# A change to a kernel

A Trainium2 kernel in raw Bass for eight cores. Each change is traced through the code before it is run; then its result is given, and at the end why.

## The inputs

From the reference program:

~~~python
kernel_name = 'mk_recurrent_d1_jaxref_2048_7b313b'
~~~

The reference program's inputs, by name, type and shape, before any split over the cores:

~~~text
L0_attn_x: float32 [2, 4096, 2048]
L0_attn_Wq: float32 [2048, 2048]
L0_attn_bq: float32 [2048]
L0_attn_Wk: float32 [2048, 2048]
L0_attn_bk: float32 [2048]
L0_attn_Wv: float32 [2048, 2048]
L0_attn_bv: float32 [2048]
L0_attn_Wo: float32 [2048, 2048]
L0_attn_bo: float32 [2048]
L0_ffn_SU_ug: float32 [2048]
L0_ffn_SU_dp: float32 [8192]
L0_ffn_Wscale_ug: float32 [16384]
L0_ffn_Wscale_dp: float32 [2048]
L0_ffn_W_up: float32 [8192, 2048]
L0_ffn_W_gate: float32 [8192, 2048]
L0_ffn_W_down: float32 [2048, 8192]
~~~

## The kernel

This version passes the check below. Parts that the changes do not touch are left out, as marked.

~~~python
import math
import numpy as np
import concourse.bass as bass
import concourse.mybir as mybir
from concourse.bass_utils import run_bass_kernel_spmd
F32 = mybir.dt.float32
F16 = mybir.dt.float16
BF16 = mybir.dt.bfloat16
AF = mybir.ActivationFunctionType
ALU = mybir.AluOpType
FAR = 1e30
def alibi_slopes(n):
# ... lines 13 to 19 left out
class Cfg:
    def __init__(self, S=4096, E=2048, I=8192):
        self.S, self.E, self.I = S, E, I
        self.QG = 128
        self.H = E // 128
        self.FT = E // 128
        self.IT = I // 128
        self.TOKF = S // 4
        self.NGRP = S // self.QG
        self.NSLOT = self.NGRP // 4
# ... lines 30 to 46 stand in the diff
    h = np.array([[1.0]], dtype=np.float32)
    while h.shape[0] < n:
        h = np.block([[h, h], [h, -h]])
    return np.kron(np.eye(copies, dtype=np.float32), h).astype(np.float32)
# ... lines 51 to 55 left out
class Tick:
    def __init__(self, eng, sem):
        self.eng, self.sem, self.n = eng, sem, 0
    def after(self, ins):
        self.n += 1
        ins.then_inc(self.sem, 1)
        self.eng.wait_ge(self.sem, self.n)
def build_program(cfg):
    S, E, I, QG = cfg.S, cfg.E, cfg.I, cfg.QG
# ... lines 65 to 72 stand in the diff
    KT = S // 128
    VCH = E // 512
    NSL = S // 512
# ... lines 76 to 82 stand in the diff
    wv_d = din("wv", [VCH, 128, FT * 512])
# ... lines 84 to 90 stand in the diff
    wd_d = din("wd", [FT, 128, I])
    h128_d = din("h128", [128, 128])
    h64x2_d = din("h64x2", [128, 128])
    h16x8_d = din("h16x8", [128, 128])
    ident_d = din("ident", [128, 128])
    out_d = nc.dram_tensor("out", [E, TOKF], F32, kind="ExternalOutput").ap()
    k_dram = nc.dram_tensor("k_scr", [H, 128, S], BF16, kind="Internal").ap()
    v_dram = nc.dram_tensor("v_scr", [H, 128, KT, 130], BF16, kind="Internal").ap()
    q_dram = nc.dram_tensor("q_scr", [H, 128, TOKF], BF16, kind="Internal").ap()
    xh_dram = nc.dram_tensor("xh_scr", [128, FT, TOKF], BF16, kind="Internal").ap()
    y_dram = nc.dram_tensor("y_scr", [128, IT, TOKF], BF16, kind="Internal").ap()
    s_dram = nc.dram_tensor("s_scr", [E, TOKF], BF16, kind="Internal").ap()
    BASE0 = ((int(nc.sbuf_base) + 63) // 64) * 64
    def at(name, shape, dt, o):
        return nc.alloc_sbuf_tensor_at(name, shape, dt, offset=BASE0 + o).ap()
# ... lines 106 to 114 left out
    ident_b = cst("ident_b", [128, 128], BF16)
# ... lines 116 to 128 left out
    sd = [cst(f"sd{i}", [128, 1], F32) for i in range(2)]
# ... lines 130 to 136 left out
    rinv = cst("rinv", [128, 2], F32)
    Ob = [cst(f"Ob{i}", [128, 128], BF16) for i in range(2)]
    R0 = ((_o[0] + 63) // 64) * 64
    szA, szB, szC, szD = FT * E * 2, FT * E * 2, FT * TOKF * 2, 2 * E * 4 + 2 * E * 2
    A = R0
    B = A + szA
    Cr = B + szB
    D = Cr + szC
    TOP = D + szD
# ... lines 146 to 159 stand in the diff
    _pB += NR * 2048
    Pb = [at(f"P{i}", [128, 512], BF16, _pB + i * 1024) for i in range(NPB)]
    _pB += NPB * 1024
    PT = [at(f"PT{i}", [128, 512], BF16, _pB + i * 1024) for i in range(NPT)]
# ... lines 164 to 171 stand in the diff
    sstg = [at(f"sstg{i}", [128, 512], BF16, kst_o + 3 * TOKF * 2 + i * 1024) for i in range(2)]
    NCH = I // 128
    zs = [at("z0", [128, NCH // 2 * TOKF], BF16, A), at("z1", [128, NCH // 2 * TOKF], BF16, B)]
    xnT = [at(f"xnT{i}", [128, FT * 512], BF16, Cr + i * FT * 512 * 2) for i in range(2)]
    YQ = 4
    yin = [at(f"yin{i}", [128, YQ * TOKF], BF16, Cr + i * YQ * TOKF * 2) for i in range(4)]
    p4c = Cr
    g_st = at("g_st", [128, 2 * FH], BF16, p4c)
    ss_st = at("ss_st", [128, 2 * FH], BF16, p4c + FH * 4)
    xf_st = at("xf_st", [128, 2 * FH], F32, p4c + FH * 8)
# ... lines 182 to 190 stand in the diff
    gs_st = at("gs_st", [128, TOKF], F32, D + 3 * FT * 256)
    th_st = at("th_st", [128, TOKF], F32, D + 3 * FT * 256 + TOKF * 4)
    WDC = 16
    NWDR = 6
    wdring = [at(f"wdring{i}", [128, WDC * 128], BF16, D + (i + 3) % 6 * WDC * 256) for i in range(NWDR)]
    assert NWDR * WDC * 256 <= szD
    def zap(c, u):
        o = (c % (NCH // 2)) * TOKF + u * UCH
        return zs[c // (NCH // 2)][:, o:o + UCH]
    pb = [nc.alloc_psum_tensor(f"pb{i}", [128, 512], F32).ap() for i in range(8)]
    pt = [pb[6].bitcast(BF16), pb[7].bitcast(BF16)]
# ... lines 202 to 227 stand in the diff
        q -= QFIRST
        return range(max(0, min(NST, q * NST // QSPAN)), max(0, min(NST, (q + 1) * NST // QSPAN)))
    def tile_of_step(i):
        return min(IT - 1, (QFIRST + (i + 1) * QSPAN // NST) // 16)
    NUG = 2 * IT
# ... lines 233 to 238 left out
            return n % 2, n // 2
        return n // NPE, n % NPE
    def wd_index(eo, q):
        return 2 * q + eo if eo < 2 else eo * NPE + q
# ... lines 243 to 249 stand in the diff
    NU = NQU + len(kv)
    act_before = list(range(NQU + 1))
    for kind, _, _ in kv:
# ... lines 253 to 260 stand in the diff
        return act_before[m]
    def ev_dve(m):
        return m - act_before[m]
    def v_end(s):
        return NQU + kv.index(("v", s, NVS - 1)) + 1
    def sub_before(m):
        if m == 0:
# ... lines 268 to 290 stand in the diff
            sp.wait_ge(sem["h1ev"], k + 1)
            sp.dma_start(xh_dram[:, ft, u * 512:u * 512 + 512],
                         vst[k % 6 // 2][:, u * 512:u * 512 + 512]).then_inc(sem["xs%d" % (k % 6)], 16)
        def load_k(h):
            sp.dma_start(kh[h % 2][:], k_dram[h, :, :]).then_inc(sem["kh%d" % (h % 2)], 16)
# ... lines 296 to 302 stand in the diff
                    sp.wait_ge(sem["ks%d" % r], 16 * len(range(r, ev_act(NU), 4)))
                for r in range(6):
                    sp.wait_ge(sem["xs%d" % r], 16 * len(range(r, 2 * FT, 6)))
                sp.dma_start(xhin.rearrange("p (c t) -> p c t", c=FT),
# ... lines 307 to 310 left out
            v = ev_dve(m)
            if ev_dve(m + 1) == v:
                if NQU <= m < NQU + FT:
                    first_x_out(2 * (m - NQU))
# ... lines 315 to 321 stand in the diff
                    sp.wait_ge(sem["evV"], v + 1)
                    sp.dma_start(v_dram[4 * vch:4 * vch + 4, :, b0:b0 + 2, :].rearrange("h p b d -> p h (b d)"),
                                 vst[v // 2 % 3].rearrange("p (h n) -> p h n", h=4),
# ... lines 325 to 352 stand in the diff
            src = y_dram.rearrange("p i t -> (p i) t")[g * YQ * 128:(g + 1) * YQ * 128, :]
            sp.dma_start(yin[g % 4].rearrange("p (c t) -> p c t", c=YQ),
                         src.rearrange("(c r) t -> r c t", r=128)).then_inc(sem["yl%d" % (g % 4)], 16)
        for gc in range(NOUT):
            eo, ps, par = gc // 2, gc % 2, gc % 2
            sp.wait_ge(sem["comb"], gc + 1)
            sp.dma_start(out_d[eo * 128:(eo + 1) * 128, ps * FH:(ps + 1) * FH],
                         res_st[:, par * FH:(par + 1) * FH]).then_inc(sem["out%d" % par], 16)
        sp.wait_ge(sem["out0"], 16 * (NOUT // 2))
        sp.wait_ge(sem["out1"], 16 * (NOUT // 2))
    @blk.gpsimd
# ... lines 364 to 386 stand in the diff
                    gp.wait_ge(sem["xs%d" % r], 16 * len(range(r, 2 * FT, 6)))
                for r in range(3):
                    ones = gp.memset(vst[r].rearrange("p (n d) -> p n d", d=130)[:, :, 128:130], 1.0)
# ... lines 390 to 398 stand in the diff
        def load_tile(n):
            src = wo_d[n - NUG] if n >= NUG else (wg_d if n % 2 == 0 else wup_d)[n // 2]
            gp.dma_start(wring[n % 3][:], src).then_inc(sem["wu%d" % (n % 3)], 16)
        for n in range(3):
            load_tile(n)
        gp.wait_ge(sem["unit"], NU)
        gp.dma_start(tails[:], tails_d[:]).then_inc(sem["table"], 16)
        gp.dma_start(ramp[:], ramp_d[:]).then_inc(sem["table"], 16)
        for n in range(3, NTILE):
            if n - 3 < NUG:
                gp.wait_ge(sem["ugmm"], 2 * (n - 2))
            else:
                gp.wait_ge(sem["womm"], 2 * (n - 2 - NUG))
            load_tile(n)
        gp.wait_ge(sem["u"], 2 * IT)
        gp.wait_ge(sem["h2mm"], 2 * IT)
        for n in range(NP):
            eo, q = wd_piece(n)
            slot = n % NWDR
            if n == 3:
                gp.wait_ge(sem["womm"], 2 * FT)
# ... lines 420 to 424 left out
    def tensor_program(pe):
        pe.wait_ge(sem["idn"], 16)
        def transposes(n):
            pe.wait_ge(sem["xn"], n + 1)
            for half in range(2):
                if n >= 1:
                    pe.wait_ge(sem["tev"], 2 * (n - 1) + half + 1)
                for b in range(8):
                    ft = half * 8 + b
                    ins = pe.transpose(pt[half][:, b * 128:(b + 1) * 128], xn[n % 2][:, ft * 128:(ft + 1) * 128],
                                       ident_b[:])
                ins.then_inc(sem["tr"], 1)
# ... lines 437 to 441 left out
                    pe.wait_ge(sem["evV"], ev_dve(m - 3))
        def first_x(k):
            ft, u = k // 2, k % 2
            pe.wait_ge(sem["hsu"], 1)
# ... lines 446 to 452 stand in the diff
            if k == 0:
                pe.wait_ge(sem["xhl"], 16)
                pe.wait_ge(sem["h1ev"], 2 * FT)
            if k >= 4:
# ... lines 457 to 459 left out
        for m in range(NU):
            for n in sub_before(m):
                transposes(n)
            bank_free(m)
            bank = pb[m % 4]
# ... lines 465 to 481 stand in the diff
                for ft in range(FT):
# ... lines 483 to 489 stand in the diff
                    o = (vch * FT + ft) * 512
                    ins = pe.matmul(bank[:, 0:512], xs[:, ft * 512 + r * 128:ft * 512 + r * 128 + 128],
                                    wv_b[:, o:o + 512], start=(ft == 0), stop=(ft == FT - 1))
            ins.then_inc(sem["unit"], 1)
# ... lines 494 to 500 left out
        pe.wait_ge(sem["evA"], ev_act(NU))
        pe.wait_ge(sem["evV"], ev_dve(NU))
        pe.wait_ge(sem["xhev"], 2 * FT)
        def scores(i):
            h, j, c = chunks[i]
            hp = h % 2
            if j == 0:
                pe.wait_ge(sem["kh%d" % hp], 16 * (h // 2 + 1))
# ... lines 509 to 547 stand in the diff
            pe.wait_ge(sem["u"], 2 * it + u + 1)
            if u == 1:
                pe.wait_ge(sem["gsd"], min(2 * IT, 2 * it + 3))
            pe.matmul(pb[1 - u][:, 0:UCH], h128_b[:], ur[it % 2][:, u * UCH:(u + 1) * UCH],
                      start=True, stop=True).then_inc(sem["h2mm"], 1)
        for it in range(IT):
            for part in range(4):
                n, u = 2 * it + part // 2, part % 2
                bank = (0, 2, 1, 2)[part]
                if part % 2 == 0:
                    pe.wait_ge(sem["wu%d" % (n % 3)], 16 * (n // 3 + 1))
                if part == 0 and it >= 2:
                    pe.wait_ge(sem["h2ev"], 2 * it - 2)
                if part == 1 and it >= 1:
                    pe.wait_ge(sem["u"], 2 * it)
                if part == 2 and it >= 1:
                    pe.wait_ge(sem["h2ev"], 2 * it - 1)
                if part == 3:
                    pe.wait_ge(sem["gsd"], 2 * it + 2)
                for quarter in range(4):
                    for ft in range(4 * quarter, 4 * quarter + 4):
                        ins = pe.matmul(pb[bank][:, 0:UCH], wring[n % 3][:, ft * 128:ft * 128 + 128],
                                        xh[:, ft * TOKF + u * UCH:ft * TOKF + u * UCH + UCH],
                                        start=(ft == 0), stop=(ft == FT - 1))
                    if quarter == 3:
                        ins.then_inc(sem["ugmm"], 1)
                    for i in steps_at(16 * it + 4 * part + quarter):
# ... lines 575 to 582 stand in the diff
                pe.wait_ge(sem["wu%d" % (n % 3)], 16 * (n // 3 + 1))
            if w >= 3:
                pe.wait_ge(sem["woev"], w - 2)
            for ein in range(H):
                ins = pe.matmul(pb[3 + w % 3][:, 0:512], wring[n % 3][:, ein * 128:ein * 128 + 128],
                                OT_sb[:, ein * TOKF + u * 512:ein * TOKF + u * 512 + 512],
                                start=(ein == 0), stop=(ein == H - 1))
            ins.then_inc(sem["womm"], 1)
            if w < 2:
                if w == 0:
                    pe.wait_ge(sem["u"], 2 * IT)
                if w == 1:
                    pe.wait_ge(sem["h2ev"], 2 * IT - 2)
# ... lines 596 to 602 left out
                pe.wait_ge(sem["h2ev"], 2 * IT)
# ... lines 604 to 610 left out
        def down(eo, c, bank):
# ... lines 612 to 616 left out
            for u in range(UPC):
                ins = pe.matmul(pb[bank + u][:, 0:UCH], w, zap(c, u), start=(c == 0), stop=(c == NCH - 1))
            if c % WDC == WDC - 1:
                ins.then_inc(sem["dnmm"], 1)
# ... lines 621 to 628 left out
        for eo in range(2, FT):
            bank = 2 * (eo % 4)
            if eo >= 4:
                pe.wait_ge(sem["gs"], 2 * (eo - 3))
            for c in range(NCH):
                down(eo, c, bank)
    @blk.vector
    def vector_program(dv):
# ... lines 637 to 643 stand in the diff
            dv.bn_aggr(mv[par][:], bnst[par][:]).then_inc(sem["agg"], 1)
        def normalise(n):
            par = n % 2
            dv.wait_ge(sem["sd"], n + 1)
            own.after(dv.reciprocal(rstd[par][:], sd[par][:]))
            if n >= 2:
                dv.wait_ge(sem["tr"], 2 * (n - 1))
            dv.tensor_scalar(xn[par][:], xin_at(n)[:], mv[par][:, 0:1], rstd[par][:, 0:1],
                             ALU.subtract, ALU.mult).then_inc(sem["xn"], 1)
        def vectors():
            dv.wait_ge(sem["c0"], 16)
            inv1 = 1.0 / math.sqrt(E)
            own.after(dv.tensor_scalar(upvec[:], upvec[:], inv1, None, ALU.mult))
            own.after(dv.tensor_mul(upvec[:], upvec[:], su_dp_l[:]))
            own.after(dv.tensor_scalar(gatevec[:], gatevec[:], 0.5 * inv1, None, ALU.mult))
# ... lines 659 to 681 stand in the diff
                    dv.wait_ge(sem["h1mm"], k + 1)
                    if k >= 6:
                        dv.wait_ge(sem["xs%d" % (k % 6)], 16 * (k // 6))
                    dv.tensor_copy(vst[k % 6 // 2][:, k % 2 * 512:k % 2 * 512 + 512],
# ... lines 686 to 692 stand in the diff
                if v == 0:
                    dv.wait_ge(sem["vone"], 1)
                dv.tensor_add(vst[v // 2 % 3].rearrange("p (h b d) -> p h b d", h=4, b=2)[:, :, v % 2, 0:128],
                              pb[m % 4].rearrange("p (h d) -> p h d", d=128),
                              bvB[:, vch * 512:vch * 512 + 512].rearrange("p (h d) -> p h d", d=128),
# ... lines 698 to 704 stand in the diff
            if i >= NR:
                dv.wait_ge(sem["ex"], i - NR + 1)
            dv.scalar_tensor_tensor(row[i % NR][:], far, cfg.slopes[h], pb[3 + i % 2][:, 0:512],
                                    ALU.mult, ALU.add).then_inc(sem["al"], 1)
        def maximum(i):
            h, j, c = chunks[i]
            s = slot_of[i]
            dv.wait_ge(sem["al"], i + 1)
            if c == 0 and s >= 6:
                dv.wait_ge(sem["mx"], s - 5)
            low = dv.tensor_reduce(mnc[:, s % 6 * 8 + c:s % 6 * 8 + c + 1], row[i % NR][:],
                                   mybir.AxisListType.X, ALU.min)
            if c == j:
                own.after(low)
                dv.tensor_reduce(mn[:, s % 6:s % 6 + 1], mnc[:, s % 6 * 8:s % 6 * 8 + j + 1],
                                 mybir.AxisListType.X, ALU.min).then_inc(sem["mx"], 1)
        def result_scaled(k):
# ... lines 722 to 738 stand in the diff
                    for i in steps_at(16 * it + 4 * part + quarter):
                        step(i)
                u = part % 2
# ... lines 742 to 755 left out
        for c in range(NCH):
            dv.wait_ge(sem["zmm"], 2 * c + 2)
            dv.tensor_copy(zap(c, 1), pb[4 + 2 * (c % 2) + 1][:, 0:UCH]).then_inc(sem["zevV"], 1)
        for gc in range(NOUT):
            par = gc % 2
            s = slice(par * FH, (par + 1) * FH)
            dv.wait_ge(sem["gs"], gc + 1)
            dv.wait_ge(sem["ld%d" % par], 32 * (gc // 2 + 1))
            if gc >= 2:
                dv.wait_ge(sem["out%d" % par], 16 * (gc // 2))
# ... lines 766 to 768 left out
    def scalar_program(ac):
        ac.dma_start(vecs[:], vecs_d[:]).then_inc(sem["c0"], 16)
        ac.wait_ge(sem["ones"], 1)
        def transposed_out(n):
# ... lines 773 to 785 stand in the diff
            ac.activation(sd[n % 2][:], mv[n % 2][:, 1:2], AF.Sqrt, bias=eps_l[:]).then_inc(sem["sd"], 1)
# ... lines 787 to 797 stand in the diff
                ac.wait_ge(sem["vec0"], 1)
            if ev_act(m + 1) > a:
                ac.wait_ge(sem["unit"], m + 1)
                if a >= 4:
                    ac.wait_ge(sem["ks%d" % (a % 4)], 16 * (a // 4))
                if m < NQU:
                    h = q_unit(m)[0]
                    ins = ac.activation(kst[a % 4][:], pb[m % 4][:, 0:512], AF.Identity, bias=bq_l[:, h:h + 1],
                                        scale=-cfg.SC)
                else:
                    h = kv[m - NQU][2]
                    ins = ac.activation(kst[a % 4][:], pb[m % 4][:, 0:512], AF.Identity, bias=bk_l[:, h:h + 1])
                ins.then_inc(sem["evA"], 1)
                ac.wait_ge(sem["evA"], a + 1)
                if m < NQU:
                    h, u = q_unit(m)
                    dst = q_dram[h, :, u * 512:u * 512 + 512]
                else:
                    _, s, h = kv[m - NQU]
                    dst = k_dram[h, :, s * 512:s * 512 + 512]
                ac.dma_start(dst, kst[a % 4][:]).then_inc(sem["ks%d" % (a % 4)], 16)
        for k in range(2 * FT):
            c, u = k // 2, k % 2
            ac.wait_ge(sem["xhmm"], k + 1)
            ac.activation(xh[:, c * TOKF + u * 512:c * TOKF + u * 512 + 512], pb[4 + k % 4][:, 0:512],
                          AF.Copy).then_inc(sem["xhev"], 1)
        def exps(k):
# ... lines 825 to 862 stand in the diff
            ac.wait_ge(sem["vs%d" % r], 16 * len(range(r, ev_dve(NU) // 2, 3)))
        for it in range(IT):
            for part in range(4):
# ... lines 866 to 868 left out
                if part < 2:
                    s = slice(part * UCH, (part + 1) * UCH)
                    ac.wait_ge(sem["ugmm"], 4 * it + part + 1)
                    if it >= 1:
                        ac.wait_ge(sem["gsd"], 2 * (it - 1) + part + 1)
                    ac.activation(th_st[:, s], pb[2 * part][:, 0:UCH], AF.Tanh,
# ... lines 875 to 885 stand in the diff
            if w >= 2:
                ac.wait_ge(sem["sp%d" % par], 16 * (w // 2))
            ac.activation(sstg[par][:], pb[3 + w % 3][:, 0:512], AF.Identity,
                          bias=bo_l[:, eo:eo + 1]).then_inc(sem["woev"], 1)
            ac.wait_ge(sem["woev"], w + 1)
            ac.dma_start(s_dram[eo * 128:eo * 128 + 128, u * 512:u * 512 + 512],
                         sstg[par][:]).then_inc(sem["sp%d" % par], 16)
            if w < 2:
                first_out(IT - 1, w)
        for c in range(NCH):
            ac.wait_ge(sem["zmm"], 2 * c + 1)
            ac.activation(zap(c, 0), pb[4 + 2 * (c % 2)][:, 0:UCH], AF.Copy).then_inc(sem["zevA"], 1)
# ... lines 898 to 900 left out
        def last_loads(gc):
            eo, ps, par = gc // 2, gc % 2, gc % 2
            s = slice(par * FH, (par + 1) * FH)
            tk0 = ps * FH
            ac.dma_start(ss_st[:, s], s_dram[eo * 128:(eo + 1) * 128, tk0:tk0 + FH]).then_inc(sem["ld%d" % par], 16)
            ac.dma_start(xf_st[:, s], xfT_d[eo * 128:(eo + 1) * 128, tk0:tk0 + FH]).then_inc(sem["ld%d" % par], 16)
        for gc in range(NOUT):
            eo, ps, par = gc // 2, gc % 2, gc % 2
            bank = 2 * (eo % 4) + ps
# ... lines 910 to 917 left out
def _host_in_maps(cfg, inputs):
    x = np.ascontiguousarray(inputs["x"], dtype=np.float32)
    h128 = build_h128()
    FT, H, VCH = cfg.FT, cfg.H, cfg.E // 512
    heads = lambda w: np.ascontiguousarray(w.reshape(H, 128, FT, 128).transpose(0, 3, 2, 1)).reshape(H, 128, cfg.E)
    wq, wk = heads(inputs["Wq"]), heads(inputs["Wk"])
# ... lines 924 to 939 left out
    for c in range(8):
        b, r = c // 4, c % 4
        grps = [cfg.grp(j, r) for j in range(cfg.NSLOT)]
        cols = np.concatenate([np.arange(g * cfg.QG, (g + 1) * cfg.QG)
# ... lines 944 to 955 stand in the diff
    return in_maps
def run(cfg, inputs):
    nc = build_program(cfg)
# ... lines 959 to 969 left out
def kernel(L0_attn_x, L0_attn_Wq, L0_attn_bq, L0_attn_Wk, L0_attn_bk,
# ... lines 971 to 973 left out
    cfg = Cfg(S=4096, E=2048, I=8192)
# ... lines 975 to 993 left out
~~~

## The check

Each version is built for the chip and then run in the instruction-level simulator with its race detector on. The run must end, and the outputs must be finite and agree with the reference within bounds. A version can fail by a data race, a semaphore race, a deadlock, NaN or inf, wrong values, a read of memory that it has not written, or a refusal by the build. The simulator fills memory that was never written with NaN and refuses most reads of bytes that still belong to an earlier tile.

## Change 1, to the kernel above

~~~diff
--- before.py
+++ after.py
@@ -30,17 +30,16 @@
         self.SC = 1.0 / math.sqrt(128.0)
         self.slopes = alibi_slopes(self.H)
     def grp(self, j, r):
-        return 4 * j + (r if j % 2 == 0 else 3 - r)
-def build_tails(cfg, r):
-    out = np.empty((2, 128, 512), np.float32)
-    for e in range(2):
-        o = cfg.grp(e, r) - 4 * e
-        x = np.arange(512)[None, :]
-        p = np.arange(128)[:, None]
-        out[e] = np.where(x <= o * 128 + p, 511 - x - 2048, FAR)
-    return np.ascontiguousarray(out.transpose(1, 0, 2)).reshape(128, 1024)
-def build_ramp():
-    m, x = np.arange(1, 8)[:, None], np.arange(512)[None, :]
+        return 4 * j + r
+def key_order(r):
+    return np.array([r] + [g for g in range(4) if g != r])
+def chunk_place(r):
+    return (key_order(r)[:, None] * 128 + np.arange(128)[None, :]).reshape(-1)
+def build_tails(r):
+    x, p = chunk_place(r)[None, :], np.arange(128)[:, None]
+    return np.ascontiguousarray(np.where(x <= r * 128 + p, 511 - x - 2048, FAR).astype(np.float32))
+def build_ramp(r):
+    m, x = np.arange(1, 8)[:, None], chunk_place(r)[None, :]
     row = (512 * m + 511 - x - 2048).reshape(1, -1).astype(np.float32)
     return np.ascontiguousarray(np.broadcast_to(row, (128, 3584)))
 def build_hd(n, copies):
@@ -65,8 +64,8 @@
     FT, IT, H = cfg.FT, cfg.IT, cfg.H
     NSLOT = cfg.NSLOT
     TOKF = cfg.TOKF
-    NSUB_F = TOKF // 128
-    NSUB = S // 128 + NSUB_F
+    NOWN = TOKF // 128
+    NSUB = S // 128
     FH = TOKF // 2
     UPC = TOKF // 512
     UCH = TOKF // UPC
@@ -76,7 +75,6 @@
     nc = bass.Bass("TRN2", target_bir_lowering=False)
     din = lambda n, sh: nc.dram_tensor(n, sh, F32, kind="ExternalInput").ap()
     x_d = din("x", [S // 128, 128, E])
-    xf_d = din("xf", [NSUB_F, 128, E])
     xfT_d = din("xfT", [E, TOKF])
     wq_d = din("wq", [H, 128, E])
     wk_d = din("wk", [H, 128, E])
@@ -84,7 +82,7 @@
     wo_d = din("wo", [FT, 128, E])
     vecs_d = din("vecs", [128, 3 * FT + 2 * H + 3 * IT])
     ramp_d = din("ramp", [128, 3584])
-    tails_d = din("tails", [128, 1024])
+    tails_d = din("tails", [128, 512])
     bv_d = din("bv", [E])
     wup_d = din("wup", [IT, 128, E])
     wg_d = din("wg", [IT, 128, E])
@@ -146,14 +144,12 @@
     LIMIT = 229300 - BASE0 - 1024
     assert TOP <= LIMIT, f"sbuf over: {TOP} > {LIMIT}"
     wk_b = at("wk_b", [128, H * E], BF16, A)
-    xnTf = at("xnTf", [128, FT * TOKF], BF16, B)
-    NWQ = 8
-    wqring = [at(f"wqring{i}", [128, E], BF16, B + FT * TOKF * 2 + i * E * 2) for i in range(NWQ)]
+    wq_b = at("wq_b", [128, H * E], BF16, B)
     wv_b = at("wv_b", [128, VCH * FT * 512], BF16, B)
     xhin = at("xhin", [128, FT * TOKF], BF16, A)
     xh = at("xh", [128, FT * TOKF], BF16, A + FT * TOKF * 2)
     OT_sb = at("OT_sb", [128, H * TOKF], BF16, A)
-    NR, NPB, NPT = 12, 8, 10
+    NR, NPB, NPT = 12, 8, 8
     vh = [at(f"vh{i}", [128, KT * 130], BF16, B + i * KT * 260) for i in range(2)]
     _pB = B + 2 * KT * 260
     row = [at(f"row{i}", [128, 512], F32, _pB + i * 2048) for i in range(NR)]
@@ -164,8 +160,8 @@
     assert _pB + NPT * 1024 <= B + szB
     kh = [at(f"kh{i}", [128, S], BF16, Cr + i * S * 2) for i in range(2)]
     ramp = at("ramp", [128, 3584], F16, Cr + 2 * S * 2)
-    tails = at("tails", [128, 1024], F32, Cr + 2 * S * 2 + 7168)
-    assert 2 * S * 2 + 7168 + 4096 <= szC
+    tails = at("tails", [128, 512], F32, Cr + 2 * S * 2 + 7168)
+    assert 2 * S * 2 + 7168 + 2048 <= szC
     qh = [at(f"qh{i}", [128, TOKF], BF16, h128su_o + i * TOKF * 2) for i in range(2)]
     ur = [at(f"ur{i}", [128, TOKF], BF16, D + 3 * FT * 256 + 2 * TOKF * 4 + i * TOKF * 2) for i in range(2)]
     yr = [at(f"yr{i}", [128, TOKF], BF16, kst_o + i * TOKF * 2) for i in range(3)]
@@ -182,9 +178,11 @@
     o_st = at("o_st", [128, 2 * FH], F32, p4c + FH * 16)
     res_st = at("res_st", [128, 2 * FH], F32, p4c + FH * 24)
     xin = [at(f"xin{i}", [128, E], F32, D + i * E * 4) for i in range(2)]
-    xin6 = xin + [at(f"xc{i}", [128, E], F32, Cr + i * E * 4) for i in range(4)]
+    xown = [at(f"xown{i}", [128, E], F32, A + i * E * 4) for i in range(NOWN)]
     def xin_at(n):
-        return xin6[n] if n < 6 else xin[n % 2]
+        return xown[n] if n < NOWN else xin[n % 2]
+    def xin_sem(n):
+        return "xl%d" % n if n < NOWN else "xr%d" % (n % 2)
     xn = [at(f"xn{i}", [128, E], BF16, D + 2 * E * 4 + i * E * 2) for i in range(2)]
     wring = [at(f"wring{i}", [128, FT * 128], BF16, D + i * FT * 256)
              for i in range(3)]
@@ -202,26 +200,32 @@
     nc.sbuf_base = BASE0 + ((TOP + 63) // 64) * 64
     blk = nc.Block()
     blk.__enter__()
-    S_NAMES = ("c0", "h128", "ones", "vec0", "hsu", "xl0", "xl1", "xl2", "xl3", "xl4", "xl5", "idn", "agg", "sd", "xn", "tr", "tev", "dch",
-               "wq0", "wq1", "wq2", "wq3", "wq4", "wq5", "wq6", "wq7", "wk0", "wk1", "wk2", "wk3", "wk4", "wk5", "wk6", "wk7",
+    S_NAMES = ("c0", "h128", "ones", "vec0", "hsu", "xl0", "xl1", "xl2", "xl3", "xl4", "xl5", "xl6", "xl7", "xr0", "xr1", "idn", "agg", "sd", "xn", "tr", "tev", "dch",
+               "wq0", "wq1", "wq2", "wq3", "wq4", "wq5", "wq6", "wq7",
+               "wq8", "wq9", "wq10", "wq11", "wq12", "wq13", "wq14", "wq15", "wk0", "wk1", "wk2", "wk3", "wk4", "wk5", "wk6", "wk7",
                "wk8", "wk9", "wk10", "wk11", "wk12", "wk13", "wk14", "wk15",
                "wv0", "wv1", "wv2", "wv3", "unit", "evA", "evV", "h1mm", "h1ev",
                "ks0", "ks1", "ks2", "ks3", "vs0", "vs1", "vs2", "xs0", "xs1", "xs2", "xs3", "xs4", "xs5", "xhl", "xhmm", "xhev", "table", "vone",
-               "qh0", "qh1", "kh0", "kh1", "vh0", "vh1", "qk", "al", "mx", "ex", "tp", "pt", "pv", "oev", "ot0", "ot1",
-               "pt0", "pt2", "pt4", "pt6", "pt8",
+               "qh0", "qh1", "kh0", "kh1", "vh0", "vh1", "qk", "al", "mx", "ex", "tp", "pt", "pv", "oev",
                "wu0", "wu1", "wu2", "ugmm", "th", "gsd", "u", "h2mm", "h2ev", "womm", "woev", "sp0", "sp1",
                "ys0", "ys1", "ys2", "yl0", "yl1", "yl2", "yl3", "zmm", "zevA", "zevV",
                "wd0", "wd1", "wd2", "wd3", "wd4", "wd5", "dnmm", "gs", "ld0", "ld1", "comb", "out0", "out1")
     sem = {n: nc.alloc_semaphore("s_" + n) for n in S_NAMES}
-    LE, LT, LV, LO = 9, 11, 16, 17
+    LE, LT, LV, LO = 9, 11, 13, 15
     chunks = [(h, j, c) for h in range(H) for j in range(NSLOT) for c in range(j + 1)]
     NK = len(chunks)
     CPH = NK // H
     NST = NK + LO + 1
     slot_of = [h * NSLOT + j for h, j, c in chunks]
     closes = [c == j for h, j, c in chunks]
-    def by_dma(k):
-        return k % 2 == 0
+    group_of_chunk, group_of_slot, NTG = [0] * NK, [0] * (H * NSLOT), 0
+    for i in range(NST):
+        if 0 <= i - LT < NK:
+            group_of_chunk[i - LT] = NTG
+            NTG += 1
+        if 0 <= i - LO < NK and closes[i - LO]:
+            group_of_slot[slot_of[i - LO]] = NTG
+            NTG += 1
     NQT = 16 * IT
     QFIRST, QSPAN = 8, NQT - 24
     def steps_at(q):
@@ -243,7 +247,6 @@
     NOUT = 2 * FT
     NQU = H * UPC
     NVS = 4 * VCH
-    VORD = (2, 3, 0, 1)
     kv = [("k", s, i) for i in range(H) for s in (0, 1)] + [("v", s, i) for s in (0, 1) for i in range(NVS)]
     for s in range(2, NSL):
         kv += [("k", s, i) for i in range(H)] + [("v", s, i) for i in range(NVS)]
@@ -253,8 +256,6 @@
         act_before.append(act_before[-1] + (kind == "k"))
     def q_unit(m):
         return 4 * (m // 8) + m % 4, m // 4 % 2
-    def wq_free(h):
-        return 8 * ((h - NWQ) // 4) + 4 + h % 4 + 1
     def wv_unit(n):
         return NQU + 2 + 9 * n // 4
     def ev_act(m):
@@ -268,23 +269,20 @@
             return [0, 1, 2, 3]
         if m < 5:
             return [3 + m]
-        if m < NQU:
-            return [8 + (m - 12) // 2] if 12 <= m < 28 and m % 2 == 0 else []
-        if m >= NU:
+        if m < NQU or m >= NU:
             return []
         kind, s, i = kv[m - NQU]
         if s < 2:
-            return [NSUB_F + 8 + i // 4] if (kind, s) == ("v", 1) and i % 4 == 2 else []
+            return [NOWN + i // 4] if (kind, s) == ("v", 1) and i % 4 == 2 else []
         i += NVS if kind == "v" else 0
-        return [NSUB_F + 4 * (s + 1) + i // 8] if 2 <= s < NSL - 1 and i % 8 == 4 else []
+        return [4 * (s + 1) + i // 8] if s < NSL - 1 and i % 8 == 4 else []
     @blk.sync
     def sync_program(sp):
         def load_x(n):
-            if n >= 6:
-                sp.wait_ge(sem["xn"], n - 1 if n >= 8 else n - 5)
-            src = xf_d[n] if n < NSUB_F else x_d[n - NSUB_F]
-            sp.dma_start(xin_at(n)[:], src).then_inc(sem["xl%d" % (n if n < 6 else n % 2)], 16)
-        for n in range(NSUB_F):
+            if n >= NOWN + 2:
+                sp.wait_ge(sem["xn"], n - 1)
+            sp.dma_start(xin_at(n)[:], x_d[n]).then_inc(sem[xin_sem(n)], 16)
+        for n in range(NOWN):
             load_x(n)
         def first_x_out(k):
             ft, u = k // 2, k % 2
@@ -296,7 +294,7 @@
             sp.dma_start(qh[h % 2][:], q_dram[h, :, :]).then_inc(sem["qh%d" % (h % 2)], 16)
         for m in range(NU):
             for n in sub_before(m + 6):
-                if n >= NSUB_F:
+                if n >= NOWN:
                     load_x(n)
             if m == NU - NVS + 3:
                 for r in range(4):
@@ -315,7 +313,7 @@
                     first_x_out(2 * (m - NQU) + 1)
             else:
                 _, s, i = kv[m - NQU]
-                vch, r = VORD[i // 4], i % 4
+                vch, r = i // 4, i % 4
                 t0 = s * 512 + r * 128
                 if v % 2 == 1:
                     b0 = t0 // 128 - 1
@@ -325,28 +323,26 @@
                                  ).then_inc(sem["vs%d" % (v // 2 % 3)], 16)
         for r in range(3):
             sp.wait_ge(sem["vs%d" % r], 16 * len(range(r, ev_dve(NU) // 2, 3)))
-        for h in range(2):
-            sp.dma_start(vh[h][:], v_dram[h].rearrange("p b d -> p (b d)")).then_inc(sem["vh%d" % h], 16)
-        def exps_transposed(k):
-            sp.wait_ge(sem["ex"], k + 1)
-            if k >= NPT:
-                sp.wait_ge(sem["pv"], k - NPT + 1)
-            sp.dma_start_transpose(PT[k % NPT].rearrange("p (b q) -> p b q", b=4), Pb[k % NPB][:],
-                                   ).then_inc(sem["pt%d" % (k % NPT)], 16)
-        def result_transposed(s):
-            h, j = s // NSLOT, s % NSLOT
-            sp.wait_ge(sem["oev"], s + 1)
-            o = h * TOKF + j * 128
-            sp.dma_start_transpose(OT_sb[:, o:o + 128].rearrange("p (b q) -> p b q", b=1), Ob[s % 2][:],
-                                   ).then_inc(sem["ot%d" % (s % 2)], 16)
-        for i in range(NST):
-            k = i - LE - 1
-            if 0 <= k < NK and by_dma(k):
-                exps_transposed(k)
-            if 0 <= i - LO < NK and closes[i - LO]:
-                result_transposed(slot_of[i - LO])
+        def load_v(h):
+            sp.dma_start(vh[h % 2][:], v_dram[h].rearrange("p b d -> p (b d)")).then_inc(sem["vh%d" % (h % 2)], 16)
+        load_v(0)
+        load_v(1)
+        for it in range(IT):
+            if it >= 1:
+                sp.wait_ge(sem["h2ev"], 2 * it)
+                sp.dma_start(y_dram[:, it - 1, :], yr[(it - 1) % 3][:]).then_inc(sem["ys%d" % ((it - 1) % 3)], 16)
+            for h in range(2, H):
+                if tile_of_step(CPH * (h - 1)) == it:
+                    sp.wait_ge(sem["qk"], CPH * (h - 1))
+                    load_k(h)
+                if tile_of_step(CPH * (h - 1) + LV) == it:
+                    sp.wait_ge(sem["pv"], CPH * (h - 1))
+                    load_v(h)
+        sp.wait_ge(sem["h2ev"], 2 * IT)
+        sp.dma_start(y_dram[:, IT - 1, :], yr[(IT - 1) % 3][:]).then_inc(sem["ys%d" % ((IT - 1) % 3)], 16)
         for r in range(3):
             sp.wait_ge(sem["ys%d" % r], 16 * len(range(r, IT, 3)))
+        sp.wait_ge(sem["al"], NK)
         for g in range(NCH // YQ):
             if g >= 4:
                 sp.wait_ge(sem["zmm"], (g - 3) * YQ * UPC)
@@ -364,23 +360,27 @@
     def gpsimd_program(gp):
         gp.dma_start(ident_b[:], ident_d[:]).then_inc(sem["idn"], 16)
         gp.memset(eps_l[:], 1e-5).then_inc(sem["ones"], 1)
-        gp.dma_start(wqring[0][:], wq_d[0]).then_inc(sem["wq0"], 16)
+        def load_q(h):
+            gp.dma_start(wq_b[:, h * E:(h + 1) * E], wq_d[h]).then_inc(sem["wq%d" % h], 16)
+        load_q(0)
         gp.wait_ge(sem["xl2"], 16)
         for h in range(1, 4):
-            gp.dma_start(wqring[h][:], wq_d[h]).then_inc(sem["wq%d" % h], 16)
+            load_q(h)
         gp.dma_start(h128_b[:], h128_d[:]).then_inc(sem["h128"], 16)
         gp.dma_start(h64x2_b[:], h64x2_d[:]).then_inc(sem["h128"], 16)
         gp.dma_start(h16x8_b[:], h16x8_d[:]).then_inc(sem["h128"], 16)
         gp.dma_start(bvB[:], bv_d.partition_broadcast(128)).then_inc(sem["h128"], 16)
-        for h in range(4, NWQ):
-            gp.dma_start(wqring[h][:], wq_d[h]).then_inc(sem["wq%d" % h], 16)
+        gp.wait_ge(sem["xl7"], 16)
+        for h in range(4, 8):
+            load_q(h)
         for m in range(1, NQU + 2 * NVS + 8):
             gp.wait_ge(sem["unit"], m)
-            for h in range(NWQ, H):
-                if wq_free(h) == m:
-                    gp.dma_start(wqring[h % NWQ][:], wq_d[h]).then_inc(sem["wq%d" % (h % NWQ)], 16)
-            if m % 2 == 0 and NQU // 2 <= m < NQU // 2 + 2 * H:
-                h = (m - NQU // 2) // 2
+            if m <= 8:
+                load_q(7 + m)
+            if m % 2 == 0 and 10 <= m < 10 + 2 * H:
+                h = (m - 10) // 2
+                if h == 0:
+                    gp.wait_ge(sem["xn"], NOWN)
                 gp.dma_start(wk_b[:, h * E:(h + 1) * E], wk_d[h]).then_inc(sem["wk%d" % h], 16)
             if m == NQU + FT + 4:
                 for r in range(6):
@@ -390,9 +390,7 @@
                 ones.then_inc(sem["vone"], 1)
             for n in range(4 * VCH):
                 if wv_unit(n) == m:
-                    g, o = VORD[n // 4], VORD[n // 4] * FT * 512 + n % 4 * 2048
-                    if n == 8:
-                        gp.wait_ge(sem["h1mm"], 2 * FT)
+                    g, o = n // 4, n * 2048
                     gp.dma_start(wv_b[:, o:o + 2048], wv_d[g][:, n % 4 * 2048:n % 4 * 2048 + 2048],
                                  ).then_inc(sem["wv%d" % g], 16)
         gp.wait_ge(sem["tr"], 2 * NSUB)
@@ -446,7 +444,7 @@
             if k >= 2:
                 pe.wait_ge(sem["h1ev"], k - 1)
             pe.matmul(pb[4 + k % 2][:, 0:512], h128su[:, ft * 128:(ft + 1) * 128],
-                      xnTf[:, ft * TOKF + u * 512:ft * TOKF + u * 512 + 512],
+                      xnT[u][:, ft * 512:ft * 512 + 512],
                       start=True, stop=True).then_inc(sem["h1mm"], 1)
         def second_x(k):
             c, u = k // 2, k % 2
@@ -465,17 +463,17 @@
             if m < NQU:
                 h, u = q_unit(m)
                 pe.wait_ge(sem["tev"], 8 * (u + 1))
-                pe.wait_ge(sem["wq%d" % (h % NWQ)], 16 * (h // NWQ + 1))
+                pe.wait_ge(sem["wq%d" % h], 16)
                 for ft in range(FT):
-                    ins = pe.matmul(bank[:, 0:512], wqring[h % NWQ][:, ft * 128:ft * 128 + 128],
-                                    xnTf[:, ft * TOKF + u * 512:ft * TOKF + u * 512 + 512],
+                    ins = pe.matmul(bank[:, 0:512], wq_b[:, h * E + ft * 128:h * E + ft * 128 + 128],
+                                    xnT[u][:, ft * 512:ft * 512 + 512],
                                     start=(ft == 0), stop=(ft == FT - 1))
                 ins.then_inc(sem["unit"], 1)
                 continue
             kind, s, i = kv[m - NQU]
             xs = xnT[s % 2]
             if i == 0:
-                pe.wait_ge(sem["tev"], 2 * NSUB_F + 8 * (s + 1))
+                pe.wait_ge(sem["tev"], 8 * (s + 1))
             if kind == "k":
                 if s == 0:
                     pe.wait_ge(sem["wk%d" % i], 16)
@@ -483,7 +481,7 @@
                     ins = pe.matmul(bank[:, 0:512], wk_b[:, i * E + ft * 128:i * E + ft * 128 + 128],
                                     xs[:, ft * 512:ft * 512 + 512], start=(ft == 0), stop=(ft == FT - 1))
             else:
-                vch, r = VORD[i // 4], i % 4
+                vch, r = i // 4, i % 4
                 if s == 0 and r == 0:
                     pe.wait_ge(sem["wv%d" % vch], 64)
                 for ft in range(FT):
@@ -509,39 +507,45 @@
                 pe.wait_ge(sem["qh%d" % hp], 16 * (h // 2 + 1))
             if i >= 2:
                 pe.wait_ge(sem["al"], i - 1)
-            pe.matmul(pb[3 + i % 2][:, 0:512], qh[hp][:, j * 128:(j + 1) * 128], kh[hp][:, c * 512:(c + 1) * 512],
+            pe.matmul(pb[3 + i % 2][:, 0:512], qh[hp][:, j * 128:(j + 1) * 128],
+                      kh[hp].rearrange("p (g c t) -> p g c t", g=4, c=NSLOT)[:, :, c, :],
                       start=True, stop=True).then_inc(sem["qk"], 1)
+        def group_free(t):
+            if t >= 2:
+                pe.wait_ge(sem["pt"], t - 1)
         def exps_transposed(k):
-            t = k // 2
+            t = group_of_chunk[k]
             pe.wait_ge(sem["ex"], k + 1)
-            if t >= 1:
-                pe.wait_ge(sem["pt"], t)
+            group_free(t)
             for b in range(4):
-                ins = pe.transpose(pt[1][:, b * 128:(b + 1) * 128], Pb[k % NPB][:, b * 128:(b + 1) * 128],
+                ins = pe.transpose(pt[t % 2][:, b * 128:(b + 1) * 128], Pb[k % NPB][:, b * 128:(b + 1) * 128],
                                    ident_b[:])
             ins.then_inc(sem["tp"], 1)
+        def result_transposed(s):
+            t = group_of_slot[s]
+            pe.wait_ge(sem["oev"], s + 1)
+            group_free(t)
+            pe.transpose(pt[t % 2][:, 0:128], Ob[s % 2][:], ident_b[:]).then_inc(sem["tp"], 1)
         def times_v(k):
             h, j, c = chunks[k]
             hp = h % 2
-            if by_dma(k):
-                pe.wait_ge(sem["pt%d" % (k % NPT)], 16 * (k // NPT + 1))
-            else:
-                pe.wait_ge(sem["pt"], k // 2 + 1)
+            pe.wait_ge(sem["pt"], group_of_chunk[k] + 1)
             if j == 0:
                 pe.wait_ge(sem["vh%d" % hp], 16 * (h // 2 + 1))
-            s = slot_of[k]
-            if c == 0 and s >= 2:
-                pe.wait_ge(sem["oev"], s - 1)
+            if c == 0 and slot_of[k] >= 1:
+                pe.wait_ge(sem["oev"], slot_of[k])
             for b in range(4):
-                n = 4 * c + b
-                ins = pe.matmul(pb[5 + s % 2][:, 0:129], PT[k % NPT][:, b * 128:(b + 1) * 128],
-                                vh[hp][:, n * 130:n * 130 + 129], start=(n == 0), stop=(n == 4 * j + 3))
+                n = NSLOT * b + c
+                ins = pe.matmul(pb[5][:, 0:129], PT[k % NPT][:, b * 128:(b + 1) * 128],
+                                vh[hp][:, n * 130:n * 130 + 129], start=(c == 0 and b == 0), stop=(c == j and b == 3))
             ins.then_inc(sem["pv"], 1)
         def step(i):
             if i < NK:
                 scores(i)
-            if 0 <= i - LT < NK and not by_dma(i - LT):
+            if 0 <= i - LT < NK:
                 exps_transposed(i - LT)
+            if 0 <= i - LO < NK and closes[i - LO]:
+                result_transposed(slot_of[i - LO])
             if 0 <= i - LV < NK:
                 times_v(i - LV)
         def first_transform(it, u):
@@ -575,8 +579,7 @@
                         step(i)
                 if part < 2 and it >= 1:
                     first_transform(it - 1, part)
-        pe.wait_ge(sem["ot0"], 16 * (H * NSLOT // 2))
-        pe.wait_ge(sem["ot1"], 16 * (H * NSLOT // 2))
+        pe.wait_ge(sem["pt"], NTG)
         for w in range(2 * FT):
             eo, u, n = w // 2, w % 2, NUG + w // 2
             if u == 0:
@@ -637,7 +640,7 @@
         own = Tick(dv, sem["dch"])
         def statistics(n):
             par = n % 2
-            dv.wait_ge(sem["xl%d" % (n if n < 6 else par)], 16 * (n // 2 - 1) if n >= 6 else 16)
+            dv.wait_ge(sem[xin_sem(n)], 16 * ((n - NOWN) // 2 + 1) if n >= NOWN else 16)
             for b in range(4):
                 ins = dv.bn_stats(bnst[par][:, 6 * b:6 * b + 6], xin_at(n)[:, b * 512:b * 512 + 512])
             own.after(ins)
@@ -659,23 +662,23 @@
             dv.tensor_mul(upvec[:], upvec[:], gatevec[:])
             dv.tensor_scalar(dnvec[:], dnvec[:], 1.0 / math.sqrt(I), None, ALU.mult)
             dv.tensor_scalar(bq_l[:], bq_l[:], -cfg.SC, None, ALU.mult).then_inc(sem["vec0"], 1)
-        for n in range(NSUB_F):
+        for n in range(NOWN):
             statistics(n)
             if n >= 1:
                 normalise(n - 1)
             if n == 1:
                 vectors()
-        normalise(NSUB_F - 1)
+        normalise(NOWN - 1)
         dv.wait_ge(sem["h128"], 64)
         for ft in range(FT):
             ins = dv.tensor_scalar(h128su[:, ft * 128:(ft + 1) * 128], h128_b[:], su_ug_l[:, ft:ft + 1], None, ALU.mult)
         ins.then_inc(sem["hsu"], 1)
         for m in range(NU):
             for n in sub_before(m + 3):
-                if n >= NSUB_F:
+                if n >= NOWN:
                     statistics(n)
             for n in sub_before(m + 2):
-                if n >= NSUB_F:
+                if n >= NOWN:
                     normalise(n)
             if NQU <= m < NQU + FT:
                 for k in (2 * (m - NQU), 2 * (m - NQU) + 1):
@@ -686,7 +689,7 @@
                                    pb[4 + k % 2][:, 0:512]).then_inc(sem["h1ev"], 1)
             v = ev_dve(m)
             if ev_dve(m + 1) > v:
-                vch = VORD[kv[m - NQU][2] // 4]
+                vch = kv[m - NQU][2] // 4
                 dv.wait_ge(sem["unit"], m + 1)
                 if v % 2 == 0 and v >= 6:
                     dv.wait_ge(sem["vs%d" % (v // 2 % 3)], 16 * (v // 6))
@@ -698,7 +701,7 @@
                               ).then_inc(sem["evV"], 1)
         def distances(i):
             h, j, c = chunks[i]
-            far = ramp[:, (j - c - 1) * 512:(j - c) * 512] if c < j else tails[:, j % 2 * 512:j % 2 * 512 + 512]
+            far = ramp[:, (j - c - 1) * 512:(j - c) * 512] if c < j else tails[:]
             if i == 0:
                 dv.wait_ge(sem["table"], 32)
             dv.wait_ge(sem["qk"], i + 1)
@@ -722,17 +725,17 @@
             s = slot_of[k]
             dv.wait_ge(sem["pv"], k + 1)
             if s >= 2:
-                dv.wait_ge(sem["ot%d" % (s % 2)], 16 * (s // 2))
-            own.after(dv.reciprocal(rinv[:, s % 2:s % 2 + 1], pb[5 + s % 2][:, 128:129]))
-            dv.tensor_scalar(Ob[s % 2][:], pb[5 + s % 2][:, 0:128], rinv[:, s % 2:s % 2 + 1], None,
+                dv.wait_ge(sem["tp"], group_of_slot[s - 2] + 1)
+            own.after(dv.reciprocal(rinv[:, s % 2:s % 2 + 1], pb[5][:, 128:129]))
+            dv.tensor_scalar(Ob[s % 2][:], pb[5][:, 0:128], rinv[:, s % 2:s % 2 + 1], None,
                              ALU.mult).then_inc(sem["oev"], 1)
         def step(i):
             if i < NK:
                 distances(i)
+            if 0 <= i - LV < NK and closes[i - LV]:
+                result_scaled(i - LV)
             if 0 <= i - 1 < NK:
                 maximum(i - 1)
-            if 0 <= i - LV < NK and closes[i - LV]:
-                result_scaled(i - LV)
         for it in range(IT):
             for part in range(4):
                 for quarter in range(4):
@@ -773,13 +776,10 @@
             for half in range(2):
                 ac.wait_ge(sem["tr"], 2 * n + half + 1)
                 f0 = half * 8
-                if n < NSUB_F:
-                    dst = xnTf.rearrange("p (f t) -> p f t", f=FT)[:, f0:f0 + 8, n * 128:(n + 1) * 128]
-                else:
-                    s, r = (n - NSUB_F) // 4, (n - NSUB_F) % 4
-                    if s >= 2 and r == 0 and half == 0:
-                        ac.wait_ge(sem["unit"], v_end(s - 2))
-                    dst = xnT[s % 2].rearrange("p (f t) -> p f t", f=FT)[:, f0:f0 + 8, r * 128:(r + 1) * 128]
+                s, r = n // 4, n % 4
+                if s >= 2 and r == 0 and half == 0:
+                    ac.wait_ge(sem["unit"], v_end(s - 2))
+                dst = xnT[s % 2].rearrange("p (f t) -> p f t", f=FT)[:, f0:f0 + 8, r * 128:(r + 1) * 128]
                 ac.activation(dst, pt[half].rearrange("p (f t) -> p f t", f=8), AF.Copy).then_inc(sem["tev"], 1)
         def deviation(n):
             ac.wait_ge(sem["agg"], n + 1)
@@ -787,11 +787,11 @@
         deviation(0)
         for m in range(NU):
             for n in sub_before(m):
-                if n + 1 < NSUB_F:
+                if n + 1 < NOWN:
                     deviation(n + 1)
                 transposed_out(n)
             for n in sub_before(m + 2):
-                if n >= NSUB_F:
+                if n >= NOWN:
                     deviation(n)
             a = ev_act(m)
             if m == 0:
@@ -825,38 +825,32 @@
             s = slot_of[k]
             ac.wait_ge(sem["mx"], s + 1)
             if k >= NPB:
-                if by_dma(k):
-                    ac.wait_ge(sem["pt%d" % ((k - NPB) % NPT)], 16 * ((k - NPB) // NPT + 1))
-                else:
-                    ac.wait_ge(sem["tp"], (k - NPB) // 2 + 1)
+                ac.wait_ge(sem["tp"], group_of_chunk[k - NPB] + 1)
             ac.activation(Pb[k % NPB][:], row[k % NR][:], AF.Exp, bias=mn[:, s % 6:s % 6 + 1],
                           scale=-1.0).then_inc(sem["ex"], 1)
         def exps_out(k):
-            ac.wait_ge(sem["tp"], k // 2 + 1)
+            t = group_of_chunk[k]
+            ac.wait_ge(sem["tp"], t + 1)
             if k >= NPT:
                 ac.wait_ge(sem["pv"], k - NPT + 1)
-            ac.activation(PT[k % NPT][:], pt[1][:, 0:512], AF.Copy).then_inc(sem["pt"], 1)
+            ac.activation(PT[k % NPT][:], pt[t % 2][:, 0:512], AF.Copy).then_inc(sem["pt"], 1)
+        def result_out(s):
+            t, o = group_of_slot[s], s // NSLOT * TOKF + s % NSLOT * 128
+            ac.wait_ge(sem["tp"], t + 1)
+            ac.activation(OT_sb[:, o:o + 128], pt[t % 2][:, 0:128], AF.Copy).then_inc(sem["pt"], 1)
         def step(i):
             if 0 <= i - LE < NK:
                 exps(i - LE)
-            if 0 <= i - LT < NK and not by_dma(i - LT):
+            if 0 <= i - LT < NK:
                 exps_out(i - LT)
+            if 0 <= i - LO < NK and closes[i - LO]:
+                result_out(slot_of[i - LO])
         def first_out(it, u):
             if u == 0 and it >= 3:
                 ac.wait_ge(sem["ys%d" % (it % 3)], 16 * (it // 3))
             ac.wait_ge(sem["h2mm"], 2 * it + u + 1)
             ac.activation(yr[it % 3][:, u * UCH:(u + 1) * UCH], pb[1 - u][:, 0:UCH],
                           AF.Copy).then_inc(sem["h2ev"], 1)
-            if u == 1:
-                ac.wait_ge(sem["h2ev"], 2 * it + 2)
-                ac.dma_start(y_dram[:, it, :], yr[it % 3][:]).then_inc(sem["ys%d" % (it % 3)], 16)
-        def load_k(h):
-            ac.wait_ge(sem["qk"], CPH * (h - 1))
-            ac.dma_start(kh[h % 2][:], k_dram[h, :, :]).then_inc(sem["kh%d" % (h % 2)], 16)
-            ac.dma_start(qh[h % 2][:], q_dram[h, :, :]).then_inc(sem["qh%d" % (h % 2)], 16)
-        def load_v(h):
-            ac.wait_ge(sem["pv"], CPH * (h - 1))
-            ac.dma_start(vh[h % 2][:], v_dram[h].rearrange("p b d -> p (b d)")).then_inc(sem["vh%d" % (h % 2)], 16)
         for r in range(4):
             ac.wait_ge(sem["ks%d" % r], 16 * len(range(r, ev_act(NU), 4)))
         for r in range(3):
@@ -875,11 +869,6 @@
                                   scale=gatevec[:, it:it + 1]).then_inc(sem["th"], 1)
                     if it >= 1:
                         first_out(it - 1, part)
-            for h in range(2, H):
-                if tile_of_step(CPH * (h - 1)) == it:
-                    load_k(h)
-                if tile_of_step(CPH * (h - 1) + LV) == it:
-                    load_v(h)
         for w in range(2 * FT):
             eo, u, par = w // 2, w % 2, w % 2
             ac.wait_ge(sem["womm"], w + 1)
@@ -944,12 +933,12 @@
                                for g in grps])
         xb = x[b]
         in_maps.append({
-            "x": xb.reshape(cfg.S // 128, 128, cfg.E),
-            "xf": np.ascontiguousarray(xb[cols]).reshape(cfg.TOKF // 128, 128, cfg.E),
+            "x": np.ascontiguousarray(xb.reshape(cfg.NSLOT, 4, 128, cfg.E)[:, key_order(r)].transpose(
+                1, 0, 2, 3)).reshape(cfg.S // 128, 128, cfg.E),
             "xfT": np.ascontiguousarray(xb.T[:, cols]),
             "wq": wq, "wk": wk, "wv": wv, "wo": wo,
             "vecs": vecs, "bv": np.ascontiguousarray(inputs["bv"]),
-            "ramp": build_ramp(), "tails": build_tails(cfg, r),
+            "ramp": build_ramp(r), "tails": build_tails(r),
             "wup": wup, "wg": wg, "wd": wd,
             "h128": h128, "h64x2": h64x2, "h16x8": h16x8, "ident": ident,
         })
~~~

### Trace

1. The hunks, in order.
- Host: `grp` becomes `4 * j + r`; `key_order`, `chunk_place`, and new `build_tails`/`build_ramp` appear; `x` is permuted; `xf` goes.
- Layout: `wq_b` fills B, `xown[0..7]` sit in A, `xnTf`, `wqring` and the Cr copies of `xin6` go; tails halves; NPT 10 to 8.
- Semaphores: `xl6`, `xl7`, `xr0/1`, `wq8..15` are added; `ot*` and `pt0..8` leave. LV=13, LO=15, with group tables.
- `sub_before`, `load_x`, the gpsimd loads and the wv order change.
- PE: q, first_x, scores (strided `kh`), all transposes on PE through pb6/pb7, `times_v` in pb5 only.
- DVE: one bank for the result, step order. ACT: `exps_out`, `result_out`. Sync: y stores, `load_k`, `load_v`, and `al >= NK`.

2. Do the permuted tokens mean the same thing everywhere? `x` is reshaped [8,4,128,E], indexed by `key_order(r)`, and transposed to [4,8,...]. So subtile n is g*8+j, and n=0..7 are groups 4j+r, in the order of `cols` and `xfT`. K position is g*1024+j*128+t. `rearrange("p (g c t) -> p g c t", g=4, c=NSLOT)[:, :, c, :]` takes 4x128=512 columns of chunk c, block b being group 4c+key_order[b]. V block `NSLOT * b + c` is the same group. `chunk_place` gives key_order[b]*128+t to ramp and tails, and the mask `x <= r * 128 + p` is causal inside the chunk. Ramp values run from -1536 to 2047, integers fp16 holds. The positions agree.

3. Is the strided `kh` operand legal? Dim 0 is the partition at one row per step; the later dims are 4 steps of 1024 elements and 128 of 1, all inside the 4096-element row. The Trainium skill's SBUF page requires partitions from dim 0 alone, which holds. The output is 512 fp32, one bank. The printed lines do not show whether the builder compares the shape [128,4,128] with [128,512]; a small doubt remains.

4. Space and early aliasing. `xown` is 8*8192=65536 bytes, exactly szA; `wq_b` is 16*2048*2=65536, exactly szB. Does `wk_b` overwrite live x? Its first load, at m=10, waits `sem["xn"], NOWN`; normalise(7) is DVE's last xown read. Does `wv_b` overwrite live wq? `wv_unit(0)` is 34 and the 32 q units are done at unit 32. The dropped `h1mm` wait guarded xnTf in B, which is gone. Closed.

5. First-phase progress. load_q(8..15) wait for units 1..8, while head 8 is first used at unit index 16. wk i is loaded after unit 10+2i and used at 32+2i. The last wv piece goes at unit 67, inside range(1,72), and vch 3 starts at index 76. No circle there.

6. Are all 32 subtiles transposed? m=0 gives 0..3, m=1..4 give 4..7, v slice 1 gives 8..11, and s=2..6 give 4(s+1)+0..3, so 12..31. `tr` reaches 64, as gpsimd expects. Slice 2 overwrites xnT[0], read now by q and first_x too: ACT waits `unit >= v_end(0)`=80. First_x belongs to units 32..47 by the DVE consumer lines, earlier on PE, which completes matmuls in order. The PE call itself is left out; the matching `h1mm` waits fix its place.

7. x loads after 8. load_x(8), (9) take fresh xin; load_x(10) waits xn>=9, normalise(8), the previous reader. Counts: n=10 waits `xr0` 16*((10-8)//2+1)=32. Timing: subtile 10 is at index 90, so sync reaches it at m=84; normalise(8) is in DVE m=80. The next load of a parity always follows a consumed one, so no semaphore has two loads in flight.

8. Group tables. At step i PE does exps then result, ACT the same, and the table numbers the same order. First trips: step 11 gives chunk 0 t=0; step 15 gives chunk 4 t=4, slot 0 t=5. `group_free(t)` waits pt>=t-1, so group t-2 left the same bank. Pb reuse waits tp of chunk k-8; PT reuse waits pv k-7. `Ob` reuse waits tp of slot s-2. The last: i=590 closes chunk 575, and NST=592 covers it.

9. Does a wait point forward? exps(k), at ACT step k+9, needs mx from DVE step at most k+8. PE transposes k at k+11, `times_v` at k+13 needs ACT step k+11. DVE scales at k+13 after pv from PE step k+13. PE's next slot start waits oev from DVE one step earlier. Tightest Ob case: slot 7 of a head closes at k, slot 1 of the next at k+3; DVE step k+16 waits PE step k+15, whose times_v(k+2) waits DVE step k+14. Backward throughout. At tile boundaries, PE part 3 waits gsd from DVE part 1, after its steps; also backward.

10. Does one pb5 collide? PE starts a slot only after `oev >= slot_of[k]`, set by the second DVE read; DVE waits pv k+1. `start` fires once per slot, and transposes clear bits in banks 6 and 7 only. Those banks were used by second_x, and PE waits `xhev` before attention.

11. mn ring of six: slot s+6 closes at least 20 chunks later; distances(i) has waited ex>=i-11 by then, so every earlier bias reader is done.

12. OT_sb at A lies over xhin: ACT writes it after waiting all `xhmm`, so PE has read xhin. PE's output projection waits `pt >= NTG`, which covers all OT writes and, through them, banks 3 to 5.

13. Sync's new loop. y store it-1 waits h2ev>=2it; ACT's reuse of yr at it=3 waits ys0>=16, issued at sync it=1. load_k(h) waits qk>=36(h-1): head h-2 finished with the same buffer; use comes 36 steps, almost four tiles, later. load_v(h) likewise on pv; h=15 falls in tile 55. K, Q and V scratch writes were awaited by sync through ks and vs.

14. yin reuses Cr: yin2 and yin3 lie on ramp and tails. `sp.wait_ge(sem["al"], NK)` covers DVE's last table read and, behind it, every score's kh read. The removed exps waits in sync had ordered this before; the new wait replaces them.

15. Weighing. No fault was found. The riskiest new access is yin over tails and kh, closed by `al >= NK`; next is the strided score operand, where only an unseen builder check could object. The expectation is a clean run with values in bounds.

Verdict before the run: it passes the check (chance of passing: 86 in 100).

### Result

The version passed the check. It also gave the right result on a Trainium2 chip.

## Why change 1 passed

A near version failed with a data race:

~~~text
PsumBankConflict: PSUM bank conflict (core 0): Activation READ(pb7) and the earlier PE WRITE(pb7) both use PSUM bank 7, partitions 0-31, and nothing orders them: the earlier instruction is PE instruction #5327 and engine Activation is only synchronized with PE instructions through #5318.
Prior Instruction I-7003 :  PE Matmult out=[dt.bfloat16@pb7_set+896:[[1024, 128], [1, 128]]] in=[dt.bfloat16@ident_b_46_set:[[128, 128], [1, 128]], dt.bfloat16@P1_92_set+384:[[512, 128], [1, 128]]] start_tensor_calc=True stop_tensor_calc=True is_transpose=True tile_size=(128, 128) tile_position=(0, 0)  update:S[s_tp]++1
[cut]
~~~

From that version to this one (the hunks that bear on the fault; 8 others are left out):

~~~diff
--- before.py
+++ after.py
@@ -220,4 +219,12 @@
     slot_of = [h * NSLOT + j for h, j, c in chunks]
     closes = [c == j for h, j, c in chunks]
+    group_of_chunk, group_of_slot, NTG = [0] * NK, [0] * (H * NSLOT), 0
+    for i in range(NST):
+        if 0 <= i - LT < NK:
+            group_of_chunk[i - LT] = NTG
+            NTG += 1
+        if 0 <= i - LO < NK and closes[i - LO]:
+            group_of_slot[slot_of[i - LO]] = NTG
+            NTG += 1
     NQT = 16 * IT
     QFIRST, QSPAN = 8, NQT - 24
@@ -488,29 +511,31 @@
                       kh[hp].rearrange("p (g c t) -> p g c t", g=4, c=NSLOT)[:, :, c, :],
                       start=True, stop=True).then_inc(sem["qk"], 1)
+        def group_free(t):
+            if t >= 2:
+                pe.wait_ge(sem["pt"], t - 1)
         def exps_transposed(k):
+            t = group_of_chunk[k]
             pe.wait_ge(sem["ex"], k + 1)
-            if k >= 2:
-                pe.wait_ge(sem["pt"], k - 1)
+            group_free(t)
             for b in range(4):
-                ins = pe.transpose(pt[1][:, k % 2 * 512 + b * 128:k % 2 * 512 + b * 128 + 128],
-                                   Pb[k % NPB][:, b * 128:(b + 1) * 128], ident_b[:])
+                ins = pe.transpose(pt[t % 2][:, b * 128:(b + 1) * 128], Pb[k % NPB][:, b * 128:(b + 1) * 128],
+                                   ident_b[:])
             ins.then_inc(sem["tp"], 1)
         def result_transposed(s):
+            t = group_of_slot[s]
             pe.wait_ge(sem["oev"], s + 1)
-            if s >= 2:
-                pe.wait_ge(sem["ot"], s - 1)
-            pe.transpose(ro[s % 2][:, 512:640], Ob[s % 2][:], ident_b[:]).then_inc(sem["rt"], 1)
+            group_free(t)
+            pe.transpose(pt[t % 2][:, 0:128], Ob[s % 2][:], ident_b[:]).then_inc(sem["tp"], 1)
         def times_v(k):
             h, j, c = chunks[k]
             hp = h % 2
-            pe.wait_ge(sem["pt"], k + 1)
+            pe.wait_ge(sem["pt"], group_of_chunk[k] + 1)
             if j == 0:
                 pe.wait_ge(sem["vh%d" % hp], 16 * (h // 2 + 1))
-            s = slot_of[k]
-            if c == 0 and s >= 2:
-                pe.wait_ge(sem["oev"], s - 1)
+            if c == 0 and slot_of[k] >= 1:
+                pe.wait_ge(sem["oev"], slot_of[k])
             for b in range(4):
                 n = NSLOT * b + c
-                ins = pe.matmul(pb[5 + s % 2][:, 0:129], PT[k % NPT][:, b * 128:(b + 1) * 128],
+                ins = pe.matmul(pb[5][:, 0:129], PT[k % NPT][:, b * 128:(b + 1) * 128],
                                 vh[hp][:, n * 130:n * 130 + 129], start=(c == 0 and b == 0), stop=(c == j and b == 3))
             ins.then_inc(sem["pv"], 1)
@@ -801,16 +826,17 @@
             ac.wait_ge(sem["mx"], s + 1)
             if k >= NPB:
-                ac.wait_ge(sem["tp"], k - NPB + 1)
+                ac.wait_ge(sem["tp"], group_of_chunk[k - NPB] + 1)
             ac.activation(Pb[k % NPB][:], row[k % NR][:], AF.Exp, bias=mn[:, s % 6:s % 6 + 1],
                           scale=-1.0).then_inc(sem["ex"], 1)
         def exps_out(k):
-            ac.wait_ge(sem["tp"], k + 1)
+            t = group_of_chunk[k]
+            ac.wait_ge(sem["tp"], t + 1)
             if k >= NPT:
                 ac.wait_ge(sem["pv"], k - NPT + 1)
-            ac.activation(PT[k % NPT][:], pt[1][:, k % 2 * 512:k % 2 * 512 + 512], AF.Copy).then_inc(sem["pt"], 1)
+            ac.activation(PT[k % NPT][:], pt[t % 2][:, 0:512], AF.Copy).then_inc(sem["pt"], 1)
         def result_out(s):
-            o = s // NSLOT * TOKF + s % NSLOT * 128
-            ac.wait_ge(sem["rt"], s + 1)
-            ac.activation(OT_sb[:, o:o + 128], ro[s % 2][:, 512:640], AF.Copy).then_inc(sem["ot"], 1)
+            t, o = group_of_slot[s], s // NSLOT * TOKF + s % NSLOT * 128
+            ac.wait_ge(sem["tp"], t + 1)
+            ac.activation(OT_sb[:, o:o + 128], pt[t % 2][:, 0:128], AF.Copy).then_inc(sem["pt"], 1)
         def step(i):
             if 0 <= i - LE < NK:
~~~

The place where this version could most easily have broken is the hand-over of transposed blocks between PE and Activation. `pt[t % 2]` puts consecutive groups in pb6 and pb7, and `group_free` waits `pt >= t - 1`, so group t-2 has been copied out of that bank before group t is written. The one table numbers chunks and results alike, and both engines take chunk before result in a step.

The near version kept every chunk in `pt[1]`, choosing a half by `k % 2 * 512`, with PE waiting only `pt >= k - 1`. That covers the read of chunk k-2. While chunk k was written into one half, Activation could be copying chunk k-1 out of the other half of pb7.

The message names a PE write at pb7+896, which is 512 + 384: the last block of an odd chunk. Activation was synchronized only through #5318, the write being #5327; the read is that of the chunk before: copies up to chunk k-2 are ordered ahead of the write by PE's wait, and the copy of chunk k itself waits for the write's own `tp` count. Disjoint columns do not help. The Trainium skill's PSUM page states the rule by bank and 32-partition quadrant, and the message applies it.

The old results went to columns 512 to 639 of `ro[s % 2]`, whose definition is not printed, while `times_v` alternated between pb5 and pb6. Now the results share the groups of pb6 and pb7, and `times_v` has pb5 alone. No run shows that older arrangement of the results failing.

The trace in hindsight. The forecast was right. Step 8 decided it: `group_free(t)` with pt >= t-1 reaches back two groups, as the near version's wait also did, but `pt[t % 2]` now puts the group in between in the other bank, which the near version lacked. Step 10 adds pb5. Recounting gives the same t=4 and t=5 at step 15, last close at 590 of 592 steps, wv at 67 and tile 55. Step 11's "at least 20 chunks later" holds; the smallest gap is 21.

Step 15 ranked yin over tails as riskiest, whereas the near version broke at the transpose bank.

Step 6's place for first_x on PE and step 9's "gsd from DVE part 1" rest on left-out lines. The result settles step 3's doubt: the builder takes the [128,4,128] operand.

To carry over. When transposes through PSUM are double-buffered, check that the two buffers lie in different banks or different 32-partition quadrants, or that the producer waits for the read of the immediately preceding group. Two column halves of one bank, on the same partitions, still conflict when nothing orders the two engines.
